# A change to a kernel

A Trainium2 kernel in raw Bass. Each change is traced through the code before it is run; then its result is given, and at the end why.

## The inputs

From the reference program:

~~~python
kernel_name = 'mk_xattn_ffn_d2_seqx_r8_c143a3'
~~~

The reference program's inputs, by name, type and shape:

~~~text
x: float32 [2, 256, 128]
ctx_1024: float32 [2, 512, 128]
mask_BxS2_bf1: bool [2, 512]
L0_xattn_Wq: float32 [128, 128]
L0_xattn_Wk: float32 [128, 128]
L0_xattn_Wv: float32 [128, 128]
L0_xattn_Wo: float32 [128, 128]
L0_xattn_bo: float32 [128]
L0_ffn_W_router: float32 [128, 8]
L0_ffn_b_router: float32 [8]
L0_ffn_W1: float32 [8, 128, 512]
L0_ffn_b1: float32 [8, 512]
L0_ffn_W2: float32 [8, 512, 128]
L0_ffn_b2: float32 [8, 128]
L1_xattn_cos: float32 [512, 32]
L1_xattn_sin: float32 [512, 32]
L1_xattn_ln_lat_g: float32 [128]
L1_xattn_ln_lat_b: float32 [128]
L1_xattn_ln_ctx_g: float32 [128]
L1_xattn_ln_ctx_b: float32 [128]
L1_xattn_Wq: float32 [128, 1024]
L1_xattn_Wkv: float32 [128, 2048]
L1_xattn_Wo: float32 [1024, 128]
L1_xattn_bo: float32 [128]
L1_ffn_weight: float32 [128, 128]
L1_ffn_bias: float32 [128]
~~~

## The kernel

This version passes the check below. Parts that the changes do not touch are left out, as marked.

~~~python
import math
from contextlib import ExitStack
import numpy as np
import concourse.bass as bass
from concourse import mybir
P = 128
B, S, S2, D = 2, 256, 512, 128
T, C = B * S, B * S2
TT, CT = T // P, C // P
QT, KT = S // P, S2 // P
H = 16
DK0 = D // H
DK1 = 64
HALF = DK1 // 2
PAIRS = H // 2
G = H // 4
E, FF, FT = 8, 4 * D, 4
NPART = 3
STACK = NPART * DK0
MAX_ROW = 0
BLOCK = MAX_ROW + NPART
MASK_ROW = BLOCK + NPART * STACK
ALL_ROWS = MASK_ROW + NPART
NEG = 1.0e10
EPS = 1e-5
CLIP = 11.0
RING = 8
RING1 = 8
GROUPS = B * G
UNITS = B * H
QG = UNITS // 4
EARLY = 8
MAGIC = 1.5 * 2.0 ** 23
def build(nc, a, out):
    f32, bf16, u8 = mybir.dt.float32, mybir.dt.bfloat16, mybir.dt.uint8
    ALU, ACT, AX = mybir.AluOpType, mybir.ActivationFunctionType, mybir.AxisListType
    ctx = ExitStack()
    with ctx:
        def sb(name, shape, dt=f32):
            return ctx.enter_context(nc.sbuf_tensor(name, shape, dt))
        def sem(name):
            return ctx.enter_context(nc.semaphore(name))
        k_scr = nc.dram_tensor("k_scr", (B, DK0, NPART, H, S2), bf16, kind="Internal").ap()
        q_scr = nc.dram_tensor("q_scr", (B, NPART, P, S), bf16, kind="Internal").ap()
        m_scr = nc.dram_tensor("m_scr", (NPART, C), bf16, kind="Internal").ap()
        reg_k = sb("reg_k", [P, 8192])
        Ks = reg_k[:, :].bitcast(bf16).rearrange("p (b h t) -> p b h t", b=B, h=H)
        kst = reg_k[:, :].rearrange("p (b a t) -> p b a t", b=B, a=PAIRS)
        reg_q = sb("reg_q", [P, 4096])
        Qs = reg_q[:, :].bitcast(bf16).rearrange("p (b h t) -> p b h t", b=B, h=H)
# ... lines 51 to 60 left out
        qf = reg_z[:, 1024:1536]
# ... lines 62 to 77 left out
        ctx_tok = sb("ctx_tok", [P, CT, D])
# ... lines 79 to 93 left out
        mpart = sb("mpart", [16, NPART, C // 16], bf16)
# ... lines 95 to 110 left out
        mv = sb("mv", [P, CT + TT, 2])
        ve = sb("ve", [P, CT + TT])
        rstd = sb("rstd", [P, CT + TT])
        shift = sb("shift", [P, CT])
        nmax = sb("nmax", [P, QG, 4 * QT])
        maxres = sb("maxres", [P, 4 * QT])
        maxpart = sb("maxpart", [P, QG, NPART, 4 * QT], bf16)
# ... lines 118 to 131 left out
        st2 = [ctx.enter_context(nc.psum_tensor(f"st{i}", [P, 1024], f32)) for i in range(2)]
        b4, b5, b6, b7 = (ctx.enter_context(nc.psum_tensor(f"b{i}", [P, 512], f32)) for i in (4, 5, 6, 7))
        bank = [st2[0][:, 0:512], st2[0][:, 512:1024], st2[1][:, 0:512], st2[1][:, 512:1024],
                b4[:, :], b5[:, :], b6[:, :], b7[:, :]]
# ... lines 136 to 143 left out
        pow_done = sem("pow_done")
# ... lines 145 to 147 left out
        k0_ps, q0_ps, v0_ps = sem("k0_ps"), sem("q0_ps"), sem("v0_ps")
        q0_f, v0_sb = sem("q0_f"), sem("v0_sb")
        kf_sb, parts, parts1 = sem("kf_sb"), sem("parts"), sem("parts1")
        mparts = sem("mparts")
        scr_k, scr_q = [sem(f"scr_k{b}") for b in range(B)], [sem(f"scr_q{b}") for b in range(B)]
        scr_m, mask_rows = sem("scr_m"), sem("mask_rows")
        stack = [[sem("stack0_0"), sem("stack0_1")], [sem("stack1")]]
        ctx_shift, ctx_normed = sem("ctx_shift"), sem("ctx_normed")
        ctxn = sem("ctxn")
        v1_ps, v1_sb = sem("v1_ps"), sem("v1_sb")
        mx_ps, mx_done = sem("mx_ps"), sem("mx_done")
        misc_ps, misc_done = sem("misc_ps"), sem("misc_done")
        mx_split = sem("mx_split")
# ... lines 161 to 177 left out
        maxima = [("mx", q, i) for q in range(QG) for i in range(4 * QT)]
        def next_maxima(n):
            for _ in range(min(n, len(maxima))):
                order.append(maxima.pop(0))
                _, q, i = order[-1]
                if i % 2 and i < 4 and q:
                    order.append(("mr", q - 1, i // 2))
                if i == 4 * QT - 1:
                    order.append(("ms", q))
            if order[-1][0] == "st":
                order.extend([("mr", QG - 1, half) for half in range(2) if ("mr", QG - 1, half) not in order][:1])
        for n in range(EARLY, 2 * CT):
            next_maxima(2)
            order.append(("v1", n))
        tail = [[("t1", b * QT), ("t1", b * QT + 1), ("t2", b), ("wo", b), ("yt", b), ("rt", b), ("wt", b), ("b2", b)]
                for b in range(B)]
        tail_at = dict(zip((20, 21, 22, 24, 27, 29), tail[0]))
        for u in range(UNITS):
            order.append(("st", u))
# ... lines 197 to 253 left out
        for item in order:
# ... lines 255 to 258 left out
        def hidden(n, f):
            return bank[6 + f // 2][:, f % 2 * S:(f % 2 + 1) * S] if n >= B * E - 2 else bank[f][:, 0:S]
        def rotated(n):
            return rot[:, n, :, 0, :] if n < G else rk1[:, n - G, :, :]
        def shipped(i, half):
            return rot[:, 2 * i:2 * i + 2, half, 0, :] if i < G // 2 else rk1[:, 2 * i - G:2 * i - G + 2, half, :]
        @block.sync
        def _(sp):
            def load(dst, src, s):
                sp.dma_start(dst, src).then_inc(s, 16)
# ... lines 269 to 276 left out
            load(b2[:, :], a["b2"], in_small)
            def read_k(b, i, heads, s):
                sp.dma_start(Ks[BLOCK + i * STACK:BLOCK + (i + 1) * STACK, b, heads, :].rearrange("p h t -> p (h t)"),
                             k_scr[b, :, :, heads, :].rearrange("d j h t -> (d j) (h t)")).then_inc(s, 16)
            def read_q(b, i, heads, s):
                n = heads.stop - heads.start
                sp.dma_start(Qs[BLOCK + i * STACK:BLOCK + (i + 1) * STACK, b, heads, :].rearrange("p h t -> p (h t)"),
                             q_scr[b, i].rearrange("(d h) t -> d h t", h=H)[:, heads, :].rearrange("d h t -> d (h t)")[:, None, :]
                             .broadcast_to([DK0, NPART, n * S])).then_inc(s, 16)
            halves = [slice(n * H // 2, (n + 1) * H // 2) for n in range(2)]
            whole = slice(0, H)
            for j in range(NPART):
                sp.wait_ge(parts, j + 1)
                sp.dma_start(k_scr[0, :, j], kparts[:, j, :]).then_inc(scr_k[0], 16)
            sp.wait_ge(parts, NPART + 1)
            sp.dma_start(q_scr[0].rearrange("i p t -> p i t"), qparts).then_inc(scr_q[0], 16)
            sp.wait_ge(mparts, 1)
            sp.dma_start(m_scr.rearrange("j (p n) -> p j n", p=16), mpart[:, :, :]).then_inc(scr_m, 16)
            sp.wait_ge(scr_k[0], 16 * NPART)
            for i in range(NPART):
                read_k(0, i, halves[0], stack[0][0])
            sp.wait_ge(scr_q[0], 16)
            for i in range(NPART):
                read_q(0, i, halves[0], stack[0][0])
            sp.wait_ge(scr_m, 16)
            for c in range(B):
                sp.dma_start(Ks[MASK_ROW:MASK_ROW + NPART, c, :, :],
                             m_scr[:, None, c * S2:(c + 1) * S2].broadcast_to([NPART, H, S2])).then_inc(mask_rows, 16)
            for i in range(NPART):
                read_k(0, i, halves[1], stack[0][1])
            for i in range(NPART):
                read_q(0, i, halves[1], stack[0][1])
            for j in range(NPART):
                sp.wait_ge(parts1, j + 1)
                sp.dma_start(k_scr[1, :, j], kparts1[:, j, :]).then_inc(scr_k[1], 16)
            sp.wait_ge(parts1, NPART + 1)
            sp.dma_start(q_scr[1].rearrange("i p t -> p i t"), qparts1).then_inc(scr_q[1], 16)
            sp.wait_ge(ones_set, 1)
            sp.dma_start(Ks[MAX_ROW:BLOCK, 1, :, :], onesb[:, None, :].broadcast_to([NPART, H, S2])).then_inc(in_ones1, 16)
            sp.wait_ge(scr_k[1], 16 * NPART)
            for i in range(NPART):
# ... lines 318 to 340 left out
        def _(pool):
            steps = [0]
            def link(ins):
                steps[0] += 1
                ins.then_inc(pool_step, 1)
                pool.wait_ge(pool_step, steps[0])
            nc.gpsimd.memset(onesb[:, :], 1.0).then_inc(ones_set, 1)
            nc.gpsimd.memset(mhalf[:, :], -0.5)
            nc.gpsimd.memset(ones[:, :], 1.0)
# ... lines 350 to 354 left out
            nc.gpsimd.affine_select(out=tri[:, :, :], in_=tri[:, :, :], compare_op=ALU.is_ge, fill=0.0,
                                    base=-1, pattern=[[1, E], [-1, E]], channel_multiplier=0).then_inc(consts, 1)
            pool.wait_ge(consts, 1)
            nc.gpsimd.memset(Qs[MAX_ROW:BLOCK, 1, :, :].bitcast(f32), 0.0).then_inc(zero_rows, 1)
            powers = [0]
            def power(tiles, first=CT):
                powers[0] += 1
                pool.wait_ge(stats, powers[0])
                nc.gpsimd.tensor_tensor(rstd[:, first:first + tiles], ve[:, first:first + tiles],
                                        mhalf[:, :].broadcast_to([P, tiles]), ALU.pow).then_inc(pow_done, 1)
            power(TT)
            power(CT, 0)
            pool.wait_ge(in_mask, 16)
            link(nc.gpsimd.tensor_scalar(mval[:, 0, :], mask16[:, :], NEG, NEG, ALU.mult, ALU.subtract))
            link(nc.gpsimd.tensor_copy(mpart[:, 0, :], mval[:, 0, :]))
            link(nc.gpsimd.tensor_tensor(mval[:, 1, :], mval[:, 0, :], mpart[:, 0, :], ALU.subtract))
            link(nc.gpsimd.tensor_copy(mpart[:, 1, :], mval[:, 1, :]))
            nc.gpsimd.tensor_tensor(mpart[:, 2, :], mval[:, 1, :], mpart[:, 1, :], ALU.subtract).then_inc(mparts, 1)
            nc.gpsimd.memset(v0[:, :, :, DK0:DK0 + 1], 1.0).then_inc(v0_ones, 1)
            done_parts = [0]
            def part(ins):
                done_parts[0] += 1
                ins.then_inc(parts1, 1)
                pool.wait_ge(parts1, done_parts[0])
            pool.wait_ge(kf_sb, 2)
            part(nc.gpsimd.tensor_copy(kparts1[:, 0, :], kf[:, S2:2 * S2]))
            link(nc.gpsimd.tensor_tensor(xb_flat, kf[:, S2:2 * S2], kparts1[:, 0, :], ALU.subtract))
            part(nc.gpsimd.tensor_copy(kparts1[:, 1, :], xb_flat))
            part(nc.gpsimd.tensor_tensor(kparts1[:, 2, :], xb_flat, kparts1[:, 1, :], ALU.subtract))
            pool.wait_ge(q0_f, 1)
            link(nc.gpsimd.tensor_copy(qparts1[:, 0, :], qf[:, S:2 * S]))
            link(nc.gpsimd.tensor_tensor(xb_flat[:, 0:S], qf[:, S:2 * S], qparts1[:, 0, :], ALU.subtract))
            link(nc.gpsimd.tensor_copy(qparts1[:, 1, :], xb_flat[:, 0:S]))
            part(nc.gpsimd.tensor_tensor(qparts1[:, 2, :], xb_flat[:, 0:S], qparts1[:, 1, :], ALU.subtract))
            pool.wait_ge(in_small, 16 * 2)
            nc.gpsimd.tensor_tensor(xb[:, :, :], x[:, :, :], bias0[:, None, :].broadcast_to([P, TT, D]),
                                    ALU.add).then_inc(xbias, 1)
            for item in order:
                kind = item[0]
                if kind == "wo":
                    power(QT)
                elif kind == "ln1":
                    _, b, i = item
                    if i < 2:
                        power(QT)
                    if i != 1:
                        continue
                    pool.wait_ge(x_new, B + b + 1)
                    nc.gpsimd.tensor_tensor(xb[:, b * QT:(b + 1) * QT, :], x[:, b * QT:(b + 1) * QT, :],
                                            bias1[:, None, :].broadcast_to([P, QT, D]), ALU.add).then_inc(xbias, 1)
                elif kind == "kp":
                    n = item[1]
                    pool.wait_ge(rot_m, n + 1)
                    for half, op in ((0, ALU.subtract), (1, ALU.add)):
                        src = rot[:, n % G, half, :, :]
                        nc.gpsimd.tensor_tensor(rotated(n)[:, half, :], src[:, 0, :], src[:, 1, :], op).then_inc(rkey_sb, 1)
                elif kind == "w1o":
                    b = item[1]
                    power(QT)
                    pool.wait_ge(sc_sb, 2 + b)
                    nc.gpsimd.tensor_tensor(xb[:, b * QT:(b + 1) * QT, :], x[:, b * QT:(b + 1) * QT, :],
                                            bias2[:, None, :].broadcast_to([P, QT, D]), ALU.add).then_inc(xbias, 1)
        @block.scalar
        def _(act):
            def load(dst, src, s):
                act.dma_start(dst, src).then_inc(s, 16)
            load(mask16[:, :], a["mask"].rearrange("a (p n) -> (a p) n", p=16), in_mask)
            act.wait_ge(ones_set, 1)
            act.dma_start(Qs[MASK_ROW:ALL_ROWS, :, :, :].rearrange("j b (g h) n -> j (b g) (h n)", h=2),
                          onesb[:, None, :].broadcast_to([NPART, B * H // 2, S2])).then_inc(in_ones, 16)
            nc.scalar.activation(Ks[MAX_ROW:BLOCK, 0, :, :].bitcast(f32), onesb[:, :].bitcast(f32)[:, None, :]
                                 .broadcast_to([NPART, H, S2 // 2]), ACT.Copy).then_inc(one_rows, 1)
            act.wait_ge(consts, 1)
            nc.scalar.activation(warm[:, :], mhalf[:, :], ACT.Exp)
            def values(n):
                act.wait_ge(v1_ps, n + 1)
                nc.scalar.activation(v1[:, n // 2, 512 * (n % 2):512 * (n % 2) + 512], bank[n % 4],
                                     ACT.Copy).then_inc(v1_sb, 1)
            def normalise(i):
                for c in range(4 * i, 4 * i + 4):
                    last = nc.scalar.activation(ctx_tok[:, c, :], ctx_tok[:, c, :], ACT.Identity, scale=rstd[:, c:c + 1],
                                                bias=shift[:, c:c + 1])
                last.then_inc(ctx_normed, 1)
            def values0(i):
                act.wait_ge(v0_ps, i + 1)
                nc.scalar.activation(v0[:, 4 * i:4 * i + 4, :, 0:DK0],
                                     bank[2 + i].rearrange("p (c h d) -> p c h d", c=4, h=H),
                                     ACT.Copy).then_inc(v0_sb, 1)
            def context(i):
                act.wait_ge(tr, 2 + i)
                nc.scalar.activation(ctxT[:, 512 * i:512 * i + 512], bank[7 * i], ACT.Identity,
                                     scale=lncol[:, 2:3], bias=lncol[:, 3:4]).then_inc(ctxn, 1)
            act.wait_ge(tr, 1)
            nc.scalar.activation(yT[:, :], bank[7], ACT.Copy).then_inc(yT_sb, 1)
            act.wait_ge(q0_ps, 1)
            nc.scalar.activation(qf, bank[6], ACT.Copy, scale=1.0 / math.sqrt(DK0)).then_inc(q0_f, 1)
            act.wait_ge(ctx_shift, 1)
            normalise(0)
            values0(0)
            normalise(1)
            act.wait_ge(in_small, 16 * 2)
            context(0)
            values0(1)
            context(1)
            for n in range(EARLY):
                values(n)
            for item in order:
                kind = item[0]
                if kind == "v1":
                    values(item[1])
                elif kind == "st":
                    u = item[1]
                    act.wait_ge(st_ps, u + 1)
                    if u >= RING:
                        act.wait_ge(pv0, u // 4 - 1)
                    if u == 6:
                        load(w1[:, :, :], a["w1"], in_w1)
                    elif u == 11:
                        load(w2[:, :, :, :], a["w2"], in_w2)
                    elif u == 16:
                        load(wk1[:, :, :], a["wk1"].rearrange("p (n c) -> p n c", n=2 * G), in_wk)
                    elif u == 18:
                        load(reg_r[:, :], a["rope"], in_rope)
                    nc.scalar.activation(prob[:, u % RING, :], st2[u % 2][:, :], ACT.Exp).then_inc(st_exp, 1)
                elif kind == "mr" and item[2] == 0:
                    b, h0 = item[1] // G, 4 * (item[1] % G)
                    act.wait_ge(misc_ps, misc[item])
                    nc.scalar.activation(Qs[MAX_ROW:BLOCK, b, h0:h0 + 2, :].rearrange("j h q -> j (h q)"),
                                         bank[7][0:NPART, :], ACT.Copy).then_inc(misc_done, 1)
                elif kind == "pv" and item[2] == KT - 1:
                    g = item[1]
                    act.wait_ge(pv0, g + 1)
                    if g == 0:
                        act.wait_ge(stack[1][0], 16 * 2 * NPART)
                    nc.scalar.activation(o0[:, g, :], bank[6][:, 0:S], ACT.Copy).then_inc(o0_sb, 1)
                elif kind == "rt":
                    b = item[1]
                    act.wait_ge(rt_lg, b + 1)
                    nc.scalar.activation(ex[:, b * QT:(b + 1) * QT, :], lg[:, b * QT:(b + 1) * QT, :],
                                         ACT.Exp).then_inc(rt_ex, 1)
                elif kind == "hid":
                    n = item[1]
                    for f in range(FT):
                        act.wait_ge(h_ps, n * FT + (f | 1 if n >= B * E - 2 else f) + 1)
                        if n >= 2:
                            act.wait_ge(y_ps, n - 1)
                        nc.scalar.activation(hT[:, n % 2, f, :], hidden(n, f), ACT.Relu,
                                             bias=b1[:, n % E, f:f + 1]).then_inc(h_sb, 1)
                elif kind == "l1t":
                    b = item[1]
                    act.wait_ge(misc_ps, misc[item])
                    nc.scalar.activation(yT[:, b * S:(b + 1) * S], bank[7][:, 0:S], ACT.Identity,
                                         scale=lncol[:, 0:1], bias=lncol[:, 1:2]).then_inc(misc_done, 1)
                elif kind == "q1":
                    g = item[1]
                    act.wait_ge(q1_ps, g + 1)
                    if g >= 2:
                        act.wait_ge(st_ps, UNITS + 4 * (g - 1))
                    nc.scalar.activation(qp[:, g % 2, :, :], bank[7 if g == 1 else 6].rearrange("p (a q) -> p a q", a=2),
                                         ACT.Copy).then_inc(q1_sb, 1)
                elif kind == "s1":
                    n = item[1]
                    if n == 0:
                        act.wait_ge(rkey_sb, 2 * B * G)
                    for u in (2 * n, 2 * n + 1):
                        act.wait_ge(st_ps, UNITS + u + 1)
                        if u >= RING1:
                            act.wait_ge(pv1, (u - RING1) // 4 + 1)
                            act.wait_ge(summed, u - RING1 + 1)
                        nc.scalar.activation(prob[:, u % RING1, :], st2[u % 2][:, :], ACT.Exp,
                                             scale=DK1 ** -0.5).then_inc(st_exp, 1)
        @block.vector
        def _(dve):
            steps = [0]
            def link(ins):
                steps[0] += 1
                ins.then_inc(dve_step, 1)
                dve.wait_ge(dve_step, steps[0])
            norms = [0]
            def norm_stats(src, first, tiles):
                for t in range(tiles):
                    last = nc.vector.bn_stats(st[:, CT + t, :], src[:, first + t, :])
                link(last)
                for t in range(tiles):
                    last = nc.vector.bn_aggr(mv[:, CT + t, :], st[:, CT + t, :])
                link(last)
                nc.vector.tensor_scalar_add(ve[:, CT:CT + tiles], mv[:, CT:CT + tiles, 1], EPS).then_inc(stats, 1)
                norms[0] += 1
            def norm_apply(dst, src, first, tiles):
                dve.wait_ge(pow_done, norms[0])
                for t in range(tiles):
                    last = nc.vector.tensor_scalar(dst[:, first + t, :], src[:, first + t, :], mv[:, CT + t, 0:1],
                                                   rstd[:, CT + t:CT + t + 1], ALU.subtract, ALU.mult)
                last.then_inc(normed, 1)
            def layer_norm(dst, src, first, tiles):
                norm_stats(src, first, tiles)
                norm_apply(dst, src, first, tiles)
            done_parts = [0]
            def part(ins):
                done_parts[0] += 1
                ins.then_inc(parts, 1)
                dve.wait_ge(parts, done_parts[0])
            def take(item):
                dve.wait_ge(misc_ps, misc[item])
            nc.vector.memset(Qs[MAX_ROW:BLOCK, 0, :, :].bitcast(f32), 0.0).then_inc(zero_rows, 1)
            dve.wait_ge(in_x, 16)
            norm_stats(x, 0, TT)
# ... lines 562 to 565 left out
            norm_apply(y, x, 0, TT)
            for c in range(CT):
                last = nc.vector.bn_aggr(mv[:, c, :], st[:, c, :])
            link(last)
            nc.vector.tensor_scalar_add(ve[:, 0:CT], mv[:, 0:CT, 1], EPS).then_inc(stats, 1)
            norms[0] += 1
            dve.wait_ge(in_maskb, 16)
            dve.wait_ge(k0_ps, 1)
            nc.vector.tensor_tensor(kf[:, 0:S2], bank[4], maskb[:, 0:S2], ALU.mult).then_inc(kf_sb, 1)
            dve.wait_ge(kf_sb, 1)
            part(nc.vector.tensor_copy(kparts[:, 0, :], kf[:, 0:S2]))
            link(nc.vector.tensor_tensor(res, kf[:, 0:S2], kparts[:, 0, :], ALU.subtract))
            dve.wait_ge(pow_done, 2)
            nc.vector.scalar_tensor_tensor(out=shift[:, :], in0=mv[:, 0:CT, 0], scalar=-1.0, in1=rstd[:, 0:CT],
                                           op0=ALU.mult, op1=ALU.mult).then_inc(ctx_shift, 1)
            part(nc.vector.tensor_copy(kparts[:, 1, :], res))
            part(nc.vector.tensor_tensor(kparts[:, 2, :], res, kparts[:, 1, :], ALU.subtract))
            dve.wait_ge(q0_f, 1)
            link(nc.vector.tensor_copy(qparts[:, 0, :], qf[:, 0:S]))
            link(nc.vector.tensor_tensor(res2, qf[:, 0:S], qparts[:, 0, :], ALU.subtract))
            link(nc.vector.tensor_copy(qparts[:, 1, :], res2))
            part(nc.vector.tensor_tensor(qparts[:, 2, :], res2, qparts[:, 1, :], ALU.subtract))
            dve.wait_ge(k0_ps, 2)
            nc.vector.tensor_tensor(kf[:, S2:2 * S2], bank[5], maskb[:, S2:2 * S2], ALU.mult).then_inc(kf_sb, 1)
            nc.vector.memset(bank[6], 0.0).then_inc(o0_sb, 1)
            mx = 0
            for item in order:
                kind = item[0]
                if kind == "mx":
                    _, q, i = item
                    mx += 1
                    dve.wait_ge(mx_ps, mx)
                    nc.vector.tensor_reduce(nmax[:, q, i:i + 1], bank[4 + mx % 2], AX.X, ALU.max,
                                            negate=True).then_inc(mx_done, 1)
                elif kind == "ms":
                    q = item[1]
                    dve.wait_ge(mx_done, mx)
                    link(nc.vector.tensor_copy(maxpart[:, q, 0, :], nmax[:, q, :]))
                    link(nc.vector.tensor_tensor(maxres[:, :], nmax[:, q, :], maxpart[:, q, 0, :], ALU.subtract))
                    link(nc.vector.tensor_copy(maxpart[:, q, 1, :], maxres[:, :]))
                    nc.vector.tensor_tensor(maxpart[:, q, 2, :], maxres[:, :], maxpart[:, q, 1, :],
                                            ALU.subtract).then_inc(mx_split, 1)
                    dve.wait_ge(mx_split, q + 1)
                elif kind == "mr" and item[2] == 1:
                    b, h0 = item[1] // G, 4 * (item[1] % G) + 2
                    take(item)
                    nc.vector.tensor_copy(Qs[MAX_ROW:BLOCK, b, h0:h0 + 2, :].rearrange("j h q -> j (h q)"),
                                          bank[7][0:NPART, :]).then_inc(misc_done, 1)
                elif kind == "t1":
                    t = item[1]
                    take(item)
                    o = bank[7].rearrange("p (h c) -> p h c", h=H)
                    link(nc.vector.reciprocal(rs0[:, t, :], o[:, :, DK0]))
                    nc.vector.tensor_tensor(on0[:, t, :, :], o[:, :, 0:DK0],
                                            rs0[:, t, :, None].broadcast_to([P, H, DK0]), ALU.mult).then_inc(misc_done, 1)
                elif kind == "t2":
                    b = item[1]
                    take(item)
                    nc.vector.tensor_copy(oT0[:, b * S:(b + 1) * S], bank[7][:, 0:S]).then_inc(misc_done, 1)
                elif kind in ("wo", "w1o"):
                    b = item[1]
                    dve.wait_ge(xbias, 1 if kind == "wo" else 1 + B)
                    take(item)
                    if item == ("w1o", 0):
                        nc.vector.tensor_scalar_mul(sc[:, 2:3], bank[7][:, S:S + 1], 1.0 / (D * D))
                    if item == ("w1o", 1):
                        for t in range(QT):
                            last = nc.vector.tensor_tensor(x[:, b * QT + t, :], bank[6 * (1 - t)][:, 0:D], xb[:, b * QT + t, :],
                                                           ALU.add)
                        last.then_inc(misc_done, 1)
                    else:
                        nc.vector.tensor_tensor(x[:, b * QT:(b + 1) * QT, :],
                                                bank[7][:, 0:S].rearrange("p (t d) -> p t d", t=QT),
                                                xb[:, b * QT:(b + 1) * QT, :], ALU.add).then_inc(misc_done, 1)
                    dve.wait_ge(misc_done, misc[item])
                    nc.vector.tensor_copy(done_col[:, :], x[:, b * QT, 0:1]).then_inc(x_new, 1)
                    norm_stats(x, b * QT, QT)
# ... lines 643 to 649 left out
                elif kind == "yt":
                    b = item[1]
                    take(item)
                    nc.vector.tensor_copy(yT[:, b * S:(b + 1) * S], bank[7][:, 0:S]).then_inc(misc_done, 1)
                elif kind == "rt":
                    b = item[1]
                    r = slice(b * QT, (b + 1) * QT)
                    take(item)
                    nc.vector.tensor_tensor(lg[:, r, :], bank[7][:, 0:QT * E].rearrange("p (t e) -> p t e", t=QT),
                                            brow[:, None, :].broadcast_to([P, QT, E]), ALU.add).then_inc(misc_done, 1)
                    dve.wait_ge(misc_done, misc[item])
                    nc.vector.tensor_reduce(top[:, r], lg[:, r, :], AX.X, ALU.max)
                    for t in range(QT):
# ... lines 663 to 667 left out
                    nc.vector.tensor_tensor(lg[:, r, :], lg[:, r, :], top[:, r, None].broadcast_to([P, QT, E]),
                                            ALU.subtract).then_inc(rt_lg, 1)
                    link(nc.vector.tensor_tensor(eq[:, :, :, :], eq[:, :, :, :],
                                                 tri[:, None, :, :].broadcast_to([P, QT, E, E]), ALU.mult))
# ... lines 672 to 678 left out
                    nc.vector.tensor_tensor(wgt[:, r, :], wgt[:, r, :], top[:, r, None].broadcast_to([P, QT, E]),
                                            ALU.mult).then_inc(rt_w, 1)
                elif kind == "wt":
                    b = item[1]
                    take(item)
                    nc.vector.tensor_copy(wT[:, b * S:(b + 1) * S], bank[7][0:E, 0:S]).then_inc(misc_done, 1)
                elif kind == "b2":
                    b = item[1]
# ... lines 687 to 743 left out
                elif kind == "nrm":
# ... lines 745 to 747 left out
                    nc.vector.tensor_tensor(oT1[:, g // G, 2 * (g % G):2 * (g % G) + 2, :],
                                            bank[4 + g % 2].rearrange("p (a q) -> p a q", a=2),
                                            rs1[:, g % 2, None, :].broadcast_to([P, 2, S]), ALU.mult).then_inc(o1_sb, 1)
                    if g == 1:
                        nc.vector.tensor_reduce(sc[:, 1:2], wf[:, :], AX.X, ALU.add,
# ... lines 753 to 767 left out
            for n in range(2):
                t = slice(n * QT, (n + 1) * QT)
                link(nc.vector.tensor_scalar(qz[:, t, :], y[:, t, :], sc[:, 6:7], MAGIC, ALU.mult, ALU.add))
                nc.vector.tensor_scalar(qzb[:, t, :], qz[:, t, :], MAGIC, -128.0, ALU.subtract, ALU.max).then_inc(qz_sb, 1)
            nc.vector.tensor_tensor(sc[:, 7:8], sc[:, 5:6], sc[:, 2:3], ALU.mult).then_inc(out_scale, 1)
            for n in range(2):
                dve.wait_ge(qz_ps, n + 1)
# ... lines 775 to 778 left out
            for n in range(2):
                t = slice(n * QT, (n + 1) * QT)
                dve.wait_ge(f_ps, n + 1)
                nc.vector.scalar_tensor_tensor(out=qz[:, t, :], in0=bank[2 * n][:, 0:S].rearrange("p (t d) -> p t d", t=QT),
                                               scalar=sc[:, 7:8], in1=xb[:, t, :], op0=ALU.mult, op1=ALU.add).then_inc(fin, 1)
        @block.tensor
        def _(pe):
            def mm(o, l, r, start=True, stop=True):
                return nc.tensor.matmul(o, l, r, start=start, stop=stop)
            def transposes(src, first, tiles, dst):
                for t in range(tiles):
                    last = nc.tensor.transpose(dst[:, t * P:(t + 1) * P], src[:, first + t, :], ident[:, :])
                return last
            def values(n):
                pe.wait_ge(ctxn, 2 if n >= CT else 1)
                if n >= 4:
                    pe.wait_ge(v1_sb, n - 3)
                elif n >= 2:
                    pe.wait_ge(v0_sb, n - 1)
                mm(bank[n % 4], ctxT[:, (n // 2) * P:(n // 2 + 1) * P],
                   wv1[:, 512 * (n % 2):512 * (n % 2) + 512]).then_inc(v1_ps, 1)
            def free(item):
                if misc[item] > 1:
                    pe.wait_ge(misc_done, misc[item] - 1)
            pe.wait_ge(in_w0, 16)
            pe.wait_ge(in_ctxT0, 16)
            mm(bank[4], l0w[:, 1, :], ctxT[:, 0:S2]).then_inc(k0_ps, 1)
            pe.wait_ge(consts, 1)
            pe.wait_ge(normed, 1)
            transposes(y, 0, TT, bank[7]).then_inc(tr, 1)
            def values0(i):
                for c in range(4):
                    ct = 4 * i + c
                    last = mm(bank[2 + i][:, c * D:(c + 1) * D], ctxT[:, ct * P:(ct + 1) * P], l0w[:, 2, :])
                last.then_inc(v0_ps, 1)
            def context(i):
                pe.wait_ge(ctx_normed, i + 1)
                transposes(ctx_tok, 4 * i, 4, bank[7 * i]).then_inc(tr, 1)
            values0(0)
            pe.wait_ge(yT_sb, 1)
            mm(bank[6], l0w[:, 0, :], yT[:, :]).then_inc(q0_ps, 1)
            context(0)
            pe.wait_ge(in_ctxT1, 16)
            mm(bank[5], l0w[:, 1, :], ctxT[:, S2:2 * S2]).then_inc(k0_ps, 1)
            values0(1)
            context(1)
            pe.wait_ge(in_wv, 16)
            for n in range(EARLY):
# ... lines 827 to 829 left out
            for item in order:
# ... lines 831 to 836 left out
                elif kind == "mx":
                    _, q, i = item
                    b, h, t = q // G, 4 * (q % G) + i // QT, i % QT
                    if q == 0 and i == 0:
                        pe.wait_ge(kf_sb, 2)
                        pe.wait_ge(mask_rows, 16 * B)
                        pe.wait_ge(in_ones, 16)
                        pe.wait_ge(one_rows, 1)
                        pe.wait_ge(zero_rows, 2)
                    if i == 0 and q < G:
                        pe.wait_ge(stack[0][q // 2], 16 * 2 * NPART)
                    elif i == 0:
                        pe.wait_ge(stack[1][0], 16 * 2 * NPART)
                        pe.wait_ge(in_ones1, 16)
                    mx += 1
                    if mx > 2:
                        pe.wait_ge(mx_done, mx - 2)
                    mm(bank[4 + mx % 2], Qs[0:ALL_ROWS, b, h, t * P:(t + 1) * P], Ks[0:ALL_ROWS, b, h, :]).then_inc(mx_ps, 1)
                elif kind == "mr":
                    _, q, half = item
                    pe.wait_ge(mx_split, q + 1)
                    for i in range(4):
                        last = mm(bank[7][0:NPART, i * P:(i + 1) * P], maxpart[:, q, :, 4 * half + i], identb[:, :])
                    last.then_inc(misc_ps, 1)
                elif kind == "st":
                    u = item[1]
                    b, h = u // H, u % H
                    if u % 4 == 0:
                        pe.wait_ge(misc_done, misc[("mr", u // 4, 1)])
                    if u == 0:
                        pe.wait_ge(v1_sb, 2 * CT)
                    if u >= 2:
                        pe.wait_ge(st_exp, u - 1)
# ... lines 870 to 905 left out
                elif kind in ("yt", "l1t"):
                    b = item[1]
                    pe.wait_ge(normed, norm[("wo", b) if kind == "yt" else ("ln1", b, 2)])
                    if sums_out:
                        pe.wait_ge(rs_sb, sums_out)
# ... lines 911 to 1085 left out
def kernel(**inputs):
# ... lines 1087 to 1091 left out
    wo = v["L1_xattn_Wo"].reshape(G, 4, 2, HALF, D).transpose(0, 2, 1, 3, 4).reshape(H * DK1, D)
    wk = wkv[:, :H * DK1].reshape(D, G, 4, 2, 32).transpose(0, 1, 3, 2, 4).reshape(D, H * DK1)
    arrays = {
# ... lines 1095 to 1106 left out
        "rope": np.tile(np.concatenate([v["L1_xattn_cos"].T, v["L1_xattn_sin"].T], axis=1), (4, 1)),
# ... lines 1108 to 1111 left out
    aps = {n: nc.dram_tensor("in_" + n, a.shape, mybir.dt.from_np(a.dtype), kind="ExternalInput").ap()
           for n, a in arrays.items()}
    out = nc.dram_tensor("out_0", (TT, P, D), mybir.dt.float32, kind="ExternalOutput").ap()
# ... lines 1115 to 1118 left out
~~~

## The check

Each version is built for the chip and then run in the instruction-level simulator with its race detector on. The run must end, and the outputs must be finite and agree with the reference within bounds. A version can fail by a data race, a semaphore race, a deadlock, NaN or inf, wrong values, a read of memory that it has not written, or a refusal by the build. The simulator fills memory that was never written with NaN and refuses most reads of bytes that still belong to an earlier tile.

## Change 1, to the kernel above

~~~diff
--- before.py
+++ after.py
@@ -29,7 +29,7 @@
 GROUPS = B * G
 UNITS = B * H
 QG = UNITS // 4
-EARLY = 8
+EARLY = 5
 MAGIC = 1.5 * 2.0 ** 23
 def build(nc, a, out):
     f32, bf16, u8 = mybir.dt.float32, mybir.dt.bfloat16, mybir.dt.uint8
@@ -151,7 +151,7 @@
         mparts = sem("mparts")
         scr_k, scr_q = [sem(f"scr_k{b}") for b in range(B)], [sem(f"scr_q{b}") for b in range(B)]
         scr_m, mask_rows = sem("scr_m"), sem("mask_rows")
-        stack = [[sem("stack0_0"), sem("stack0_1")], [sem("stack1")]]
+        stack = [[sem(f"stack0_{n}") for n in range(G)], [sem("stack1")]]
         ctx_shift, ctx_normed = sem("ctx_shift"), sem("ctx_normed")
         ctxn = sem("ctxn")
         v1_ps, v1_sb = sem("v1_ps"), sem("v1_sb")
@@ -187,7 +187,7 @@
             if order[-1][0] == "st":
                 order.extend([("mr", QG - 1, half) for half in range(2) if ("mr", QG - 1, half) not in order][:1])
         for n in range(EARLY, 2 * CT):
-            next_maxima(2)
+            next_maxima(2 if n < EARLY + 8 else 0)
             order.append(("v1", n))
         tail = [[("t1", b * QT), ("t1", b * QT + 1), ("t2", b), ("wo", b), ("yt", b), ("rt", b), ("wt", b), ("b2", b)]
                 for b in range(B)]
@@ -283,29 +283,26 @@
                 sp.dma_start(Qs[BLOCK + i * STACK:BLOCK + (i + 1) * STACK, b, heads, :].rearrange("p h t -> p (h t)"),
                              q_scr[b, i].rearrange("(d h) t -> d h t", h=H)[:, heads, :].rearrange("d h t -> d (h t)")[:, None, :]
                              .broadcast_to([DK0, NPART, n * S])).then_inc(s, 16)
-            halves = [slice(n * H // 2, (n + 1) * H // 2) for n in range(2)]
+            quarters = [slice(4 * n, 4 * n + 4) for n in range(G)]
             whole = slice(0, H)
+            sp.wait_ge(mparts, 1)
+            sp.dma_start(m_scr.rearrange("j (p n) -> p j n", p=16), mpart[:, :, :]).then_inc(scr_m, 16)
+            sp.wait_ge(scr_m, 16)
+            for c in range(B):
+                sp.dma_start(Ks[MASK_ROW:MASK_ROW + NPART, c, :, :],
+                             m_scr[:, None, c * S2:(c + 1) * S2].broadcast_to([NPART, H, S2])).then_inc(mask_rows, 16)
             for j in range(NPART):
                 sp.wait_ge(parts, j + 1)
                 sp.dma_start(k_scr[0, :, j], kparts[:, j, :]).then_inc(scr_k[0], 16)
             sp.wait_ge(parts, NPART + 1)
             sp.dma_start(q_scr[0].rearrange("i p t -> p i t"), qparts).then_inc(scr_q[0], 16)
-            sp.wait_ge(mparts, 1)
-            sp.dma_start(m_scr.rearrange("j (p n) -> p j n", p=16), mpart[:, :, :]).then_inc(scr_m, 16)
             sp.wait_ge(scr_k[0], 16 * NPART)
-            for i in range(NPART):
-                read_k(0, i, halves[0], stack[0][0])
             sp.wait_ge(scr_q[0], 16)
-            for i in range(NPART):
-                read_q(0, i, halves[0], stack[0][0])
-            sp.wait_ge(scr_m, 16)
-            for c in range(B):
-                sp.dma_start(Ks[MASK_ROW:MASK_ROW + NPART, c, :, :],
-                             m_scr[:, None, c * S2:(c + 1) * S2].broadcast_to([NPART, H, S2])).then_inc(mask_rows, 16)
-            for i in range(NPART):
-                read_k(0, i, halves[1], stack[0][1])
-            for i in range(NPART):
-                read_q(0, i, halves[1], stack[0][1])
+            for n in range(G):
+                for i in range(NPART):
+                    read_q(0, i, quarters[n], stack[0][n])
+                for i in range(NPART):
+                    read_k(0, i, quarters[n], stack[0][n])
             for j in range(NPART):
                 sp.wait_ge(parts1, j + 1)
                 sp.dma_start(k_scr[1, :, j], kparts1[:, j, :]).then_inc(scr_k[1], 16)
@@ -363,13 +360,13 @@
                 nc.gpsimd.tensor_tensor(rstd[:, first:first + tiles], ve[:, first:first + tiles],
                                         mhalf[:, :].broadcast_to([P, tiles]), ALU.pow).then_inc(pow_done, 1)
             power(TT)
-            power(CT, 0)
             pool.wait_ge(in_mask, 16)
             link(nc.gpsimd.tensor_scalar(mval[:, 0, :], mask16[:, :], NEG, NEG, ALU.mult, ALU.subtract))
             link(nc.gpsimd.tensor_copy(mpart[:, 0, :], mval[:, 0, :]))
             link(nc.gpsimd.tensor_tensor(mval[:, 1, :], mval[:, 0, :], mpart[:, 0, :], ALU.subtract))
             link(nc.gpsimd.tensor_copy(mpart[:, 1, :], mval[:, 1, :]))
             nc.gpsimd.tensor_tensor(mpart[:, 2, :], mval[:, 1, :], mpart[:, 1, :], ALU.subtract).then_inc(mparts, 1)
+            power(CT, 0)
             nc.gpsimd.memset(v0[:, :, :, DK0:DK0 + 1], 1.0).then_inc(v0_ones, 1)
             done_parts = [0]
             def part(ins):
@@ -381,7 +378,7 @@
             link(nc.gpsimd.tensor_tensor(xb_flat, kf[:, S2:2 * S2], kparts1[:, 0, :], ALU.subtract))
             part(nc.gpsimd.tensor_copy(kparts1[:, 1, :], xb_flat))
             part(nc.gpsimd.tensor_tensor(kparts1[:, 2, :], xb_flat, kparts1[:, 1, :], ALU.subtract))
-            pool.wait_ge(q0_f, 1)
+            pool.wait_ge(q0_f, 2)
             link(nc.gpsimd.tensor_copy(qparts1[:, 0, :], qf[:, S:2 * S]))
             link(nc.gpsimd.tensor_tensor(xb_flat[:, 0:S], qf[:, S:2 * S], qparts1[:, 0, :], ALU.subtract))
             link(nc.gpsimd.tensor_copy(qparts1[:, 1, :], xb_flat[:, 0:S]))
@@ -391,7 +388,16 @@
                                     ALU.add).then_inc(xbias, 1)
             for item in order:
                 kind = item[0]
-                if kind == "wo":
+                if kind == "ms":
+                    q = item[1]
+                    pool.wait_ge(mx_done, (q + 1) * 4 * QT)
+                    link(nc.gpsimd.tensor_copy(maxpart[:, q, 0, :], nmax[:, q, :]))
+                    link(nc.gpsimd.tensor_tensor(maxres[:, :], nmax[:, q, :], maxpart[:, q, 0, :], ALU.subtract))
+                    link(nc.gpsimd.tensor_copy(maxpart[:, q, 1, :], maxres[:, :]))
+                    nc.gpsimd.tensor_tensor(maxpart[:, q, 2, :], maxres[:, :], maxpart[:, q, 1, :],
+                                            ALU.subtract).then_inc(mx_split, 1)
+                    pool.wait_ge(mx_split, q + 1)
+                elif kind == "wo":
                     power(QT)
                 elif kind == "ln1":
                     _, b, i = item
@@ -430,8 +436,8 @@
                 act.wait_ge(v1_ps, n + 1)
                 nc.scalar.activation(v1[:, n // 2, 512 * (n % 2):512 * (n % 2) + 512], bank[n % 4],
                                      ACT.Copy).then_inc(v1_sb, 1)
-            def normalise(i):
-                for c in range(4 * i, 4 * i + 4):
+            def normalise(first, end):
+                for c in range(first, end):
                     last = nc.scalar.activation(ctx_tok[:, c, :], ctx_tok[:, c, :], ACT.Identity, scale=rstd[:, c:c + 1],
                                                 bias=shift[:, c:c + 1])
                 last.then_inc(ctx_normed, 1)
@@ -444,16 +450,19 @@
                 act.wait_ge(tr, 2 + i)
                 nc.scalar.activation(ctxT[:, 512 * i:512 * i + 512], bank[7 * i], ACT.Identity,
                                      scale=lncol[:, 2:3], bias=lncol[:, 3:4]).then_inc(ctxn, 1)
+            act.wait_ge(ctx_shift, 1)
+            normalise(0, 2)
             act.wait_ge(tr, 1)
             nc.scalar.activation(yT[:, :], bank[7], ACT.Copy).then_inc(yT_sb, 1)
+            normalise(2, 4)
             act.wait_ge(q0_ps, 1)
-            nc.scalar.activation(qf, bank[6], ACT.Copy, scale=1.0 / math.sqrt(DK0)).then_inc(q0_f, 1)
-            act.wait_ge(ctx_shift, 1)
-            normalise(0)
+            nc.scalar.activation(qf[:, 0:S], bank[6][:, 0:S], ACT.Copy, scale=1.0 / math.sqrt(DK0)).then_inc(q0_f, 1)
+            normalise(4, 6)
             values0(0)
-            normalise(1)
             act.wait_ge(in_small, 16 * 2)
             context(0)
+            normalise(6, 8)
+            nc.scalar.activation(qf[:, S:2 * S], bank[6][:, S:2 * S], ACT.Copy, scale=1.0 / math.sqrt(DK0)).then_inc(q0_f, 1)
             values0(1)
             context(1)
             for n in range(EARLY):
@@ -476,8 +485,8 @@
                     elif u == 18:
                         load(reg_r[:, :], a["rope"], in_rope)
                     nc.scalar.activation(prob[:, u % RING, :], st2[u % 2][:, :], ACT.Exp).then_inc(st_exp, 1)
-                elif kind == "mr" and item[2] == 0:
-                    b, h0 = item[1] // G, 4 * (item[1] % G)
+                elif kind == "mr":
+                    b, h0 = item[1] // G, 4 * (item[1] % G) + 2 * item[2]
                     act.wait_ge(misc_ps, misc[item])
                     nc.scalar.activation(Qs[MAX_ROW:BLOCK, b, h0:h0 + 2, :].rearrange("j h q -> j (h q)"),
                                          bank[7][0:NPART, :], ACT.Copy).then_inc(misc_done, 1)
@@ -569,15 +578,15 @@
             link(last)
             nc.vector.tensor_scalar_add(ve[:, 0:CT], mv[:, 0:CT, 1], EPS).then_inc(stats, 1)
             norms[0] += 1
+            dve.wait_ge(pow_done, 2)
+            nc.vector.scalar_tensor_tensor(out=shift[:, :], in0=mv[:, 0:CT, 0], scalar=-1.0, in1=rstd[:, 0:CT],
+                                           op0=ALU.mult, op1=ALU.mult).then_inc(ctx_shift, 1)
             dve.wait_ge(in_maskb, 16)
             dve.wait_ge(k0_ps, 1)
             nc.vector.tensor_tensor(kf[:, 0:S2], bank[4], maskb[:, 0:S2], ALU.mult).then_inc(kf_sb, 1)
             dve.wait_ge(kf_sb, 1)
             part(nc.vector.tensor_copy(kparts[:, 0, :], kf[:, 0:S2]))
             link(nc.vector.tensor_tensor(res, kf[:, 0:S2], kparts[:, 0, :], ALU.subtract))
-            dve.wait_ge(pow_done, 2)
-            nc.vector.scalar_tensor_tensor(out=shift[:, :], in0=mv[:, 0:CT, 0], scalar=-1.0, in1=rstd[:, 0:CT],
-                                           op0=ALU.mult, op1=ALU.mult).then_inc(ctx_shift, 1)
             part(nc.vector.tensor_copy(kparts[:, 1, :], res))
             part(nc.vector.tensor_tensor(kparts[:, 2, :], res, kparts[:, 1, :], ALU.subtract))
             dve.wait_ge(q0_f, 1)
@@ -586,6 +595,7 @@
             link(nc.vector.tensor_copy(qparts[:, 1, :], res2))
             part(nc.vector.tensor_tensor(qparts[:, 2, :], res2, qparts[:, 1, :], ALU.subtract))
             dve.wait_ge(k0_ps, 2)
+            dve.wait_ge(q0_f, 2)
             nc.vector.tensor_tensor(kf[:, S2:2 * S2], bank[5], maskb[:, S2:2 * S2], ALU.mult).then_inc(kf_sb, 1)
             nc.vector.memset(bank[6], 0.0).then_inc(o0_sb, 1)
             mx = 0
@@ -597,20 +607,6 @@
                     dve.wait_ge(mx_ps, mx)
                     nc.vector.tensor_reduce(nmax[:, q, i:i + 1], bank[4 + mx % 2], AX.X, ALU.max,
                                             negate=True).then_inc(mx_done, 1)
-                elif kind == "ms":
-                    q = item[1]
-                    dve.wait_ge(mx_done, mx)
-                    link(nc.vector.tensor_copy(maxpart[:, q, 0, :], nmax[:, q, :]))
-                    link(nc.vector.tensor_tensor(maxres[:, :], nmax[:, q, :], maxpart[:, q, 0, :], ALU.subtract))
-                    link(nc.vector.tensor_copy(maxpart[:, q, 1, :], maxres[:, :]))
-                    nc.vector.tensor_tensor(maxpart[:, q, 2, :], maxres[:, :], maxpart[:, q, 1, :],
-                                            ALU.subtract).then_inc(mx_split, 1)
-                    dve.wait_ge(mx_split, q + 1)
-                elif kind == "mr" and item[2] == 1:
-                    b, h0 = item[1] // G, 4 * (item[1] % G) + 2
-                    take(item)
-                    nc.vector.tensor_copy(Qs[MAX_ROW:BLOCK, b, h0:h0 + 2, :].rearrange("j h q -> j (h q)"),
-                                          bank[7][0:NPART, :]).then_inc(misc_done, 1)
                 elif kind == "t1":
                     t = item[1]
                     take(item)
@@ -812,11 +808,11 @@
                     last = mm(bank[2 + i][:, c * D:(c + 1) * D], ctxT[:, ct * P:(ct + 1) * P], l0w[:, 2, :])
                 last.then_inc(v0_ps, 1)
             def context(i):
-                pe.wait_ge(ctx_normed, i + 1)
+                pe.wait_ge(ctx_normed, 2 * i + 2)
                 transposes(ctx_tok, 4 * i, 4, bank[7 * i]).then_inc(tr, 1)
-            values0(0)
             pe.wait_ge(yT_sb, 1)
             mm(bank[6], l0w[:, 0, :], yT[:, :]).then_inc(q0_ps, 1)
+            values0(0)
             context(0)
             pe.wait_ge(in_ctxT1, 16)
             mm(bank[5], l0w[:, 1, :], ctxT[:, S2:2 * S2]).then_inc(k0_ps, 1)
@@ -844,7 +840,7 @@
                         pe.wait_ge(one_rows, 1)
                         pe.wait_ge(zero_rows, 2)
                     if i == 0 and q < G:
-                        pe.wait_ge(stack[0][q // 2], 16 * 2 * NPART)
+                        pe.wait_ge(stack[0][q], 16 * 2 * NPART)
                     elif i == 0:
                         pe.wait_ge(stack[1][0], 16 * 2 * NPART)
                         pe.wait_ge(in_ones1, 16)
~~~

### Trace

1. The hunks, in order.
- `EARLY` goes from 8 to 5, moving v1 tiles between the prologue and `order`.
- `stack[0]` becomes G = 4 semaphores.
- `next_maxima` takes 2 for n < 13, else 0.
- SP: the `m_scr` write and mask-row reads move first. Batch 0 of `Qs`/`Ks` is read in quarters, q before k.
- Pool: `power(CT, 0)` follows the mask split, the `q0_f` wait becomes 2, and `ms` arrives.
- ACT: `normalise` runs in four pairs, `qf` is evacuated in halves, and both `mr` halves run here.
- DVE: `shift` moves up, a `q0_f` 2 wait is added, and `ms` and `mr` half 1 are removed.
- PE: `ctx_normed` waits become 2i+2, q0 precedes `values0(0)`, and mx waits `stack[0][q]`.

2. `order`: the loop runs n = 5..15. n = 5..12 take 2 maxima each, 16 in all, as the old n = 8..15 did. n = 13 calls `next_maxima(0)`; `order[-1]` is then `("v1", 12)`, so the index is valid and no `st` branch fires. v1 covers 0..4 in the prologue and 5..15 in `order`: each of the 16 once.

3. v1 banks: `values(5)` uses bank 1 and waits `v1_sb` 2, so tile 1 has been evacuated. `values(4)` waits `v1_sb` 1 for bank 0. `values(2)` and `values(3)` wait `v0_sb` 1 and 2 for banks 2 and 3. Tile 15 waits `v1_sb` 12. st 0 waits `v1_sb` 16 before taking banks 0 and 1. These are all right.

4. Does an early `mr` write bank 7 while ACT still reads the context(1) transposes from it? Formerly v1 8 led the list. Now n = 5, 6, 7 carry q0 maxima 0..5, n = 8 carries 6, 7 and `ms 0`, then `("v1", 8)` waits `ctxn` 2. `mr(0,0)` follows q1 i = 1, at n = 9. PE has passed `ctxn` 2 by then, and that increment belongs to ACT's read of bank 7. The bank is free, by one position in the list.

5. Banks 4 and 5: the first mx goes to bank 5 and waits `kf_sb` 2, which DVE raises on its read of bank 5 after its read of bank 4. That wait stands.

6. SP: `mparts` is now waited first. It needs Pool past `power(TT)` (`stats` 1, from x) and `in_mask`, the first load on ACT. Neither needs SP's later commands. `scr_m` 16 orders the DRAM read behind the write. Mask rows are partitions 75..77, blocks are 3..74, and the rows written by ACT are 0..2: disjoint. The DMAs lost their former place behind `scr_k[0]` and `scr_q[0]`. Could `kparts`, `qparts` or `res` be views inside `reg_k`? Their definitions are left out, and no printed line puts them there.

7. Quarters: `slice(4n, 4n+4)` with n = 0..3 covers 16 heads. Each semaphore gets 3 q and 3 k DMAs, 96, and the wait is `16 * 2 * NPART` = 96, the full total, so no partial count is relied on. Maxima of q read heads 4q..4q+3, matching `stack[0][q]`. In `read_q`, n·S = 1024 matches the four-head destination. `scr_k[0]` 48 and `scr_q[0]` 16 precede all reads. The Trainium skill's DMA page makes only the full count mean landed data; both are full counts.

8. Pool start: `power(CT, 0)` still waits `stats` 2. DVE raises `stats` 2 without waiting on the mask split, then waits `pow_done` 2. No cycle. `shift` reads `mv` after `link(last)` and `rstd` after `pow_done` 2, so its earlier place is ordered. `res` still has its link before `kparts[:, 1, :]` is made.

9. ACT against PE: `ctx_shift` needs DVE and Pool, and nothing of PE. ACT raises `ctx_normed` 1, evacuates `yT` on `tr` 1, then raises 2. PE waits `yT_sb`, issues q0 and `values0(0)`, and waits `ctx_normed` 2 before transposing tiles 0..3. ACT takes `q0_ps`, raises 3, runs `values0(0)`, then `context(0)` on `tr` 2. `normalise(6, 8)` raises 4, and PE's context(1) waits 2·1+2 = 4. Every wait points at an earlier producer.

10. Does ACT's `context(0)` overwrite `ctxT` before the raw values are read? The transposes raising `tr` 2 come after k0 and `values0(0)` on PE, and the skill's TensorE page has matmuls complete in program order. `values0(1)` reads columns 512..1023; ACT overwrites them on `tr` 3, after it. Ordered.

11. `qf` halves: DVE on `q0_f` 1 reads `qf[:, 0:S]` only. Pool reads `qf[:, S:2 * S]` on `q0_f` 2. ACT's second read of bank 6 is before `q0_f` 2, which DVE now awaits ahead of `memset(bank[6])`. ACT reaches it with PE's `tr` 2, and PE does not need `kf_sb` 2 until mx. There is neither a bank collision nor a cycle.

12. `ms` on Pool: `mx_done` gets one increment per maximum in (q, i) order, so `(q+1)*8` is exactly group q, final value 64. Operands `nmax`, `maxpart`, `maxres` are SBUF, legal for GpSimd. Each dependent op is linked through `pool_step`. The last write raises `mx_split`, waited by Pool before `maxres` is reused and by PE before `mr`. DVE no longer awaits its own reductions, but it does not read `nmax` either.

13. `mr` on ACT: half 1 gives h0 = 4(q%G)+2, as DVE had. `misc_done` still receives one increment per `mr`. The `st` wait on `misc[("mr", u // 4, 1)]` is kept. The `Qs` rows are overwritten only after their maxima: mx → `mx_done` → `mx_split` → `misc_ps`. The printed `mr` branch shows no `free(item)`; lines 831 to 836 are left out and may hold it. Engines changed, but the numbering did not.

14. Could the shared list now deadlock? ACT at `mr(q,1)` waits PE, which waits Pool's `ms q`, which waits DVE's maxima of q. All stand earlier in `order`. Pool's `power` at `wo` waits for `stats` from DVE's same item; DVE gets there without a later `ms`. PE's mx needs `mx_done` two behind. Dependencies point backwards, so it progresses.

15. Weighing: no fault appears on the printed lines. The riskiest new access is the early `mr(0,0)` write to bank 7, closed by `pe.wait_ge(ctxn, 2 if n >= CT else 1)` at tile 8. Next is the earlier bank 6 memset hazard, closed by `dve.wait_ge(q0_f, 2)`. What remains is unprinted: placement of the views in step 6 and other waits on renamed counts; were one wrong, a data race would be met first. The forecast is a pass.

Verdict before the run: it passes the check (chance of passing: 83 in 100).

### Result

The version passed the check. It also gave the right result on a Trainium2 chip.

## Why change 1 passed

A near version failed with a data race:

~~~text
RaceCondition: Single-core race (core 0)
READ(ctx_tok) without proper synchronization with prior op WRITE(ctx_tok) which is Activation instruction #8, but this READ is only synchronized with Activation instructions through #7.
Prior Instruction I-350 : ACT Activation out=[dt.float32@ctx_tok_set+256:[[1024, 128], [1, 128]]] in=[dt.float32@ctx_tok_set+256:[[1024, 128], [1, 128]], dt.float32@shift_set+2:[[8, 128], [1, 1]], dt.float32@rstd_set+2:[[12, 128], [1, 1]], 0] func=ActivationFunctionType.Identity 
[cut]
~~~

From that version to this one:

~~~diff
--- before.py
+++ after.py
@@ -809,5 +809,5 @@
                 last.then_inc(v0_ps, 1)
             def context(i):
-                pe.wait_ge(ctx_normed, i + 1)
+                pe.wait_ge(ctx_normed, 2 * i + 2)
                 transposes(ctx_tok, 4 * i, 4, bank[7 * i]).then_inc(tr, 1)
             pe.wait_ge(yT_sb, 1)
~~~

`context(i)` transposes ctx tiles 4i..4i+3. Before the change one `normalise(i)` did all four and raised `ctx_normed` once, so `i + 1` covered them. The change makes four calls of two tiles, (0, 2), (2, 4), (4, 6) and (6, 8), each raising it once. Tiles 0..3 are complete at 2 and tiles 4..7 at 4, which is what `pe.wait_ge(ctx_normed, 2 * i + 2)` asks for.

The near version kept `i + 1`, so `context(0)` waited for 1, which covers tiles 0 and 1 only. Its message names a write at `ctx_tok_set+256` with operands `shift_set+2` and `rstd_set+2`. With 128 elements per tile, that is tile 2, the first of `normalise(2, 4)`. The code also explains "only synchronized with Activation instructions through #7": PE had waited on `yT_sb`, and ACT issues the yT evacuation just before tile 2. That yT is #7 is likely, since the message does not name it. The READ is likely the `context(0)` transposes.

The rule comes from the code and the message: where nothing else orders the read, a threshold must be at least the increments raised once the last tile read is written, and a count that is still reached. The passing version also ran correctly on the chip. The near version on a chip: not run.

The trace in hindsight. The forecast was right. Step 9 decided it: it followed the four `ctx_normed` increments and matched them to waits of 2 and 4. It did not test what the old threshold would leave uncovered, such as tiles 2 and 3 in `context(0)`.

Step 4 has two false phrases. "Formerly v1 8 led the list": two maxima came before it. "by one position in the list": `("mr", 0, 0)` stands three entries after `("v1", 8)`, behind two maxima. The ordering it claims still holds.

Step 6 rested on left-out definitions of `kparts`, `qparts` and `res`, and step 13 on the left-out lines around the `mr` branch. The pass shows no race there in the simulator, and the chip run gave the right result.

To carry over. When one signalled block of work is split into several calls that each raise the same semaphore, recount every wait on it against the last tile its reader touches.
